# A change to a kernel

A Trainium2 kernel in raw Bass. Each change is traced through the code before it is run; then its result is given, and at the end why.

## The inputs

From the reference program:

~~~python
kernel_name = 'mk_seq_preln_d1_jaxref_r8_549cf1'
_drawn_inputs = setup_inputs
def setup_inputs(seed: int=0):
    np.random.seed(seed)
    _w = jnp.asarray
    def _L0_attn_setup():
        import jax, jax.numpy as jnp
        import numpy as np
        EPS = 1e-05
        HEADS = 16
        DIM_HEAD = 64
        SCALE = DIM_HEAD ** (-0.5)
        def _layernorm(x, g, b):
            mu = jnp.mean(x, axis=-1, keepdims=True)
            var = jnp.var(x, axis=-1, keepdims=True)
            return (x - mu) * jax.lax.rsqrt(var + EPS) * g + b
        key = jax.random.key(seed)
        ks = jax.random.split(key, 4)
        b, n, dim = (2, 256, 128)
        inner = HEADS * DIM_HEAD
        x = jax.random.normal(ks[0], (b, n, dim), dtype=jnp.float32)
        Wq = jax.random.normal(ks[1], (dim, inner), dtype=jnp.float32) * dim ** (-0.5)
        Wkv = jax.random.normal(ks[2], (dim, 2 * DIM_HEAD), dtype=jnp.float32) * dim ** (-0.5)
        Wo = jax.random.normal(ks[3], (inner, dim), dtype=jnp.float32) * inner ** (-0.5)
        return {'x': x, 'ln1_g': jnp.ones((dim,), jnp.float32), 'ln1_b': jnp.zeros((dim,), jnp.float32), 'Wq': Wq, 'Wkv': Wkv, 'Wo': Wo, 'ln2_g': jnp.ones((dim,), jnp.float32), 'ln2_b': jnp.zeros((dim,), jnp.float32)}
    _L0_attn_in = _L0_attn_setup()
    def _L0_ffn_setup():
        import jax, jax.numpy as jnp
        import numpy as np
        H = 128
        F = 512
        E = 8
        TOP_K = 2
        B, S = (1, 256)
        key = jax.random.key(seed)
        k0, k1, k2, k3 = jax.random.split(key, 4)
        hidden_states = jax.random.normal(k0, (B, S, H), dtype=jnp.float32)
        gate_w = jax.random.normal(k1, (E, H), dtype=jnp.float32) * 0.02
        gate_up_w = jax.random.normal(k2, (E, 2 * F, H), dtype=jnp.float32) * 0.02
        down_w = jax.random.normal(k3, (E, H, F), dtype=jnp.float32) * 0.02
        return {'hidden_states': hidden_states, 'gate_w': gate_w, 'gate_up_w': gate_up_w, 'down_w': down_w}
    _L0_ffn_in = _L0_ffn_setup()
    _d = {'L0_attn_x': _L0_attn_in['x'], 'L0_attn_ln1_g': _L0_attn_in['ln1_g'], 'L0_attn_ln1_b': _L0_attn_in['ln1_b'], 'L0_attn_Wq': _L0_attn_in['Wq'], 'L0_attn_Wkv': _L0_attn_in['Wkv'], 'L0_attn_Wo': _L0_attn_in['Wo'], 'L0_attn_ln2_g': _L0_attn_in['ln2_g'], 'L0_attn_ln2_b': _L0_attn_in['ln2_b'], 'L0_ffn_gate_w': _L0_ffn_in['gate_w'], 'L0_ffn_gate_up_w': _L0_ffn_in['gate_up_w'], 'L0_ffn_down_w': _L0_ffn_in['down_w']}
    _x0 = _d['L0_attn_x']
    _d['L0_attn_x'] = jax.random.normal(jax.random.fold_in(jax.random.key(seed), 1), (4, 512, 128), dtype=_x0.dtype)
    del _x0
    return _d
def setup_inputs(seed=0):
    import zlib
    import numpy as np
    out = dict(_drawn_inputs(seed))
    spreads = {'L0_attn_ln1_g': (1.0, 0.2),
     'L0_attn_ln1_b': (0.0, 0.1),
     'L0_attn_ln2_g': (1.0, 0.2),
     'L0_attn_ln2_b': (0.0, 0.1)}
    factors = {'L0_ffn_gate_w': 8.0, 'L0_ffn_gate_up_w': 8.0, 'L0_ffn_down_w': 8.0}
    for name, (base, spread) in spreads.items():
        noise = np.random.default_rng([zlib.crc32(name.encode()), seed]).standard_normal(out[name].shape)
        drawn = base * np.exp(spread * noise) if base else spread * noise
        out[name] = jnp.asarray(drawn.astype(out[name].dtype))
    for name, factor in factors.items():
        out[name] = (out[name] * factor).astype(out[name].dtype)
    return out
~~~

## The kernel

This version passes the check below. Parts that the changes do not touch are left out, as marked.

~~~python
from contextlib import ExitStack
import concourse.bass as bass
from concourse import mybir
F32 = mybir.dt.float32
F32R = mybir.dt.float32r
U32 = mybir.dt.uint32
ALU = mybir.AluOpType
ACT = mybir.ActivationFunctionType
AX_X = mybir.AxisListType.X
P = 128
HEADS = 16
DH = 64
EPS = 1e-5
UH = 8
# ... lines 15 to 21 stand in the diff
    slots, lead = UH * JT, MAX_LEAD
    placed = []
    def place(slot, order, kind, u, a):
        placed.append((slot, order, (kind, u, a)))
    for n, kind in enumerate(IN_STEPS):
        place(FIRST_V_AT if kind in ("V", "VC") else -1000 + n, 4, kind, 0, 0)
        for b in range(1, units // 2):
            place(2 * slots * (b - 1) + IN_AT[n] + (LATER if b == 1 else 0), 4, kind, b, 0)
    for b in range(units // 2 - 1):
        at, lag = (AFTER_AT, 2) if b < units // 2 - 2 else (LATE_AFTER_AT, 0.25)
        for n, kind in enumerate(AFTER_STEPS):
# ... lines 33 to 35 left out
    for pair in range(units * UP):
        u, p = divmod(pair, UP)
        at = (-30, -13, *FIRST_Q_AT)[pair] if pair < 4 else 8 * pair - 19 - lead
# ... lines 39 to 48 left out
    for n, (head, _) in enumerate(shifts(units)):
        place(FIRST_SHIFT_AT[n] if n < 2 else JT * head - lead + 1, 3, "SHIFT", n, 0)
    for u in range(units):
        after = slots * (u + 1)
# ... lines 53 to 69 left out
AFTER_AT = (29, 30, 33, 43, 51, 52, 54, 54, 55, 57, 58, 60, 63, 67, 69, 71, 72, 73)
LATE_AFTER_AT = (29, 30, 33, 41, 45, 47, 48, 48, 49, 50, 52, 53, 54, 55, 56, 58, 59, 60)
# ... lines 72 to 79 left out
FIRST_Q_AT = (-3, 3)
# ... lines 81 to 84 left out
def shifts(units):
    return [(0, 2), (2, 2)] + [(head, 4) for head in range(4, units * UH, 4)]
EXPERTS = 8
# ... lines 88 to 95 stand in the diff
def kernel_body(nc, x, ln1_g, ln1_b, wq, wkv, wo, ln2_g, ln2_b, gate_wT, gate_upT, downT,
                              eye, head_rows, sum_rows, low_parts, lower, out):
    NB, S, D = x.shape
    T = NB * S
    TPB = S // P
    E = gate_wT.shape[1]
    F = gate_upT.shape[2] // 2
    FC = F // P
    UNITS = NB * HEADS // UH
# ... lines 105 to 108 left out
    out_t = out.rearrange("b (p t) d -> b p t d", t=TPB)
    sorted_rows = nc.dram_tensor("sorted_rows", [(E + 1) * T, ROW], F32).ap()
    parts = nc.dram_tensor("parts", [TOP_K * T, P], F32).ap()
# ... lines 112 to 118 stand in the diff
    shift_heads = shifts(UNITS)
    first_heads = [head for head, _ in shift_heads]
    last_unit = UNITS - 1
    with ExitStack() as whole:
        def sb(stack, name, shape, dt=F32):
            return stack.enter_context(nc.sbuf_tensor(name, shape, dt))
        def ps(stack, name, shape):
            return stack.enter_context(nc.psum_tensor(name, shape, F32))
        def sem(name):
            return whole.enter_context(nc.semaphore(name))
# ... lines 129 to 143 left out
        before = sb(whole, "before", [P, P])
        ones = sb(whole, "ones", [P, P])
# ... lines 146 to 164 left out
        place_f = sb(whole, "place_f", [P, TOP_K, TPB])
        place_i = sb(whole, "place_i", [P, TOP_K, TPB], U32)
        more = sb(whole, "more", [P, E])
# ... lines 168 to 180 stand in the diff
        rih = sb(whole, "rih", [P, S], F32R)
        rhl = sb(whole, "rhl", [P, S], F32R)
        low_rows = sb(whole, "low_rows", [P, 1])
# ... lines 184 to 188 left out
        pv_ps = ps(whole, "pv_ps", [P, S])
        sum_ps = ps(whole, "sum_ps", [P, S])
# ... lines 191 to 215 left out
        rows_filled = sem("rows_filled")
        picked_ready = sem("picked_ready")
        rank_mm = sem("rank_mm")
        rank_read = sem("rank_read")
        place_ready = sem("place_ready")
        rows_sent = sem("rows_sent")
# ... lines 222 to 227 stand in the diff
            count["dve"] += 1
            dve.wait_ge(dve_own, count["dve"])
        def link_pool(pool, ins):
            ins.then_inc(pool_own, 1)
            count["pool"] += 1
            pool.wait_ge(pool_own, count["pool"])
# ... lines 234 to 246 left out
        def ln_rsqrt(pool, twice=False):
            scale, add = (1.0 + EPS, EPS * EPS) if twice else (1.0, EPS)
# ... lines 249 to 266 left out
        def after_tensor(pe, kind, b, bank):
# ... lines 268 to 285 left out
            if kind == "RANK":
                pe.wait_ge(picked_ready, b + 1)
                if b == 0:
                    pe.wait_ge(consts_set, 1)
                nc.tensor.matmul(bank[:, 0:TPB * E], before[:, :], picked[:, :, :].rearrange("p t e -> p (t e)"),
# ... lines 291 to 297 stand in the diff
        def after_scalar(act, kind, b, bank):
            if b == LB and kind in ("YT", "YADD", "XNORM"):
                return
            if kind == "YT":
                act.wait_ge(y_turned, b + 1)
                nc.scalar.activation(z[:, :, :], bank[:, :].rearrange("p (t d) -> p t d", d=P),
                                     ACT.Copy).then_inc(z_ready, 1)
            if kind == "YADD":
                ln_apply(act, z, z).then_inc(y_normed, 1)
            if kind == "XNORM":
                if b >= 1:
                    act.wait_ge(x3_turned, b)
                    act.wait_ge(x3_copied, b)
                    act.wait_ge(rows_sent, 16 * TOP_K * TPB * b)
                ln_apply(act, xr[:, 0, :, 0:P], x1[:, b * TPB:(b + 1) * TPB, :]).then_inc(x3_ready, 1)
            if kind == "X3T":
                act.wait_ge(x3_turned, b + 1)
                nc.scalar.activation(x3T[:, :], bank[:, :], ACT.Copy).then_inc(x3T_ready, 1)
                act.wait_ge(x3_ready, b + 1)
                nc.scalar.activation(xr[:, 1, :, 0:P], xr[:, 0, :, 0:P], ACT.Copy).then_inc(x3_copied, 1)
            if kind == "CHOOSE0":
                act.wait_ge(logit_less, b + 1)
                nc.scalar.activation(pr[:, :, :], pr[:, :, :], ACT.Exp).then_inc(prob_exp, 1)
# ... lines 321 to 326 left out
        def after_gpsimd(pool, kind, b):
            if kind in ("YSTAT", "XSTAT"):
                if b == LB:
                    count["ln_pool"] += 1
                    pool.wait_ge(ln_stats, count["ln_pool"])
                    nc.gpsimd.tensor_tensor(rstd[:, :], var_eps[:, :], minus_half[:, :], ALU.pow).then_inc(ln_rstd, 1)
                else:
                    ln_rsqrt(pool)
            if kind == "YADD" and b < LB:
                pool.wait_ge(y_normed, b + 1)
                pool.wait_ge(x1_offset, b + 1)
                tiles = x1[:, b * TPB:(b + 1) * TPB, :]
                link_pool(pool, nc.gpsimd.tensor_tensor(z[:, :, :], z[:, :, :],
                                                        g2[:, :].unsqueeze(1).broadcast_to([P, TPB, P]), ALU.mult))
                nc.gpsimd.tensor_tensor(tiles, tiles, z[:, :, :], ALU.add).then_inc(y_added, 1)
            if kind == "PLACE":
                if b == 0:
                    pool.wait_ge(rows_filled, 16 * FILLS)
                else:
                    pool.wait_ge(rows_sent, 16 * TOP_K * TPB * b)
                link_pool(pool, nc.gpsimd.tensor_copy(xr[:, :, :, P + 1].bitcast(U32), ids[:, b, :, :]))
                pool.wait_ge(place_ready, b + 1)
                pool.wait_ge(x3_copied, b + 1)
        def send_rows(i):
            n, t = divmod(i, TPB)
            nc.gpsimd.indirect_dma_start(
                out=sorted_rows, out_offset=bass.IndirectOffsetOnAxis(ap=place_i[:, n, t:t + 1], axis=0),
                in_=xr[:, n, t, :], in_offset=None, bounds_check=E * T - 1,
                oob_is_err=False).then_inc(rows_sent, 16)
# ... lines 356 to 395 left out
        def after_vector(dve, kind, b, bank):
# ... lines 397 to 451 left out
            if kind == "PLACE":
                dve.wait_ge(rank_mm, b + 1)
                if b == 0:
# ... lines 455 to 461 stand in the diff
                        in1=bank[:, TPB * E:(TPB + 1) * E].unsqueeze(2).broadcast_to([P, E, JS]), op0=ALU.add,
                        op1=ALU.is_lt)
                counted.then_inc(rank_read, 1)
                dve.wait_ge(rank_read, b + 1)
                link(dve, nc.vector.tensor_tensor(of_pick[:, :, :, :], pick[:, :, :, :],
                                                  rank[:, :, :].unsqueeze(1).broadcast_to([P, TOP_K, TPB, E]),
# ... lines 468 to 496 stand in the diff
                link(dve, nc.vector.tensor_tensor(passed[:, 0:count, :], passed[:, 0:count, :],
# ... lines 498 to 516 stand in the diff
            pv_mm raw_ready prob_folded head_sum sum_mm recip_done norm_mm ao_ready
            out_mm""".split()
# ... lines 519 to 532 left out
        def tail_vector(dve, kind, u, a):
# ... lines 534 to 555 left out
        def tail_scalar(act, kind, u, a):
            if kind == "RAW":
                k = u * UP + a
                act.wait_ge(pv_mm, k + 1)
                if k >= RAW_SLOTS:
                    act.wait_ge(ao_ready, k - RAW_SLOTS + 1)
                nc.scalar.activation(raw[:, k % RAW_SLOTS, :], pv_ps[:, :], ACT.Copy).then_inc(raw_ready, 1)
            if kind == "OUT" and (u * UP + a) % PAIRS == PAIRS - 1:
                b = (u * UP + a) // PAIRS
                act.wait_ge(out_mm, PAIRS * (b + 1))
                if b >= 1:
                    act.wait_ge(y_turned, b)
                if b >= 1:
                    act.wait_ge(logit_mm, b)
                nc.scalar.activation(yT[:, :], y_ps[:, :], ACT.Copy).then_inc(y_ready, 1)
# ... lines 571 to 601 left out
        tail_steps = [step for step in steps[last_pv:] if step[0] in ("RAW", "RECIP", "RSPLIT", "NORM", "OUT")]
        assert all(step in tail_steps or step[0] in ("PV", "SUM") for step in steps[last_pv:])
        steps = [step for step in steps if step not in tail_steps]
        with ExitStack() as att:
            q_hl = sb(att, "q_hl", [P, Q_SLOTS, S], F32R)
            q_hm = sb(att, "q_hm", [P, Q_SLOTS, S], F32R)
# ... lines 608 to 620 left out
            wvh = sb(att, "wvh", [P, DH], F32R)
            wvl = sb(att, "wvl", [P, DH], F32R)
            rowmax = sb(att, "rowmax", [P, 2, TPB, 4])
# ... lines 624 to 630 stand in the diff
            hs_raw = prob[:, 1, 1, :].rearrange("p (u n) -> p u n", n=P)
            max_ps = ps(att, "max_ps", [P, 2, S])
# ... lines 633 to 638 stand in the diff
            @block.sync
            def _(sp):
                sp.dma_start(x1[:, 0:TPB, :], x_t[0]).then_inc(x1_in[0], 16)
                for dst, src in ((ident[:, :], eye), (gcol[:, :], ln1_g.rearrange("(p o) -> p o", o=1)),
                                 (bcol[:, :], ln1_b.rearrange("(p o) -> p o", o=1)),
                                 (hs_raw, head_rows), (sumsel[:, :, :], sum_rows), (low_rows[:, :], low_parts)):
                    sp.dma_start(dst, src).then_inc(consts_in, 16)
                sp.dma_start(wk_raw[:, 0:DH], wkv[:, 0:DH]).then_inc(wkv_in, 16)
                sp.dma_start(wk_raw[:, DH:P], wkv[:, 0:DH]).then_inc(wkv_in, 16)
                sp.dma_start(wv_raw, wkv[:, DH:2 * DH]).then_inc(wkv_in, 16)
                sp.dma_start(wq_raw, wq).then_inc(wq_in, 16)
                sp.dma_start(wof[:, :, :], wo.rearrange("(c p) n -> p c n", p=P)).then_inc(wo_in, 16)
                for b in range(1, NB):
                    sp.dma_start(x1[:, b * TPB:(b + 1) * TPB, :], x_t[b]).then_inc(x1_in[b], 16)
                for dst, src in ((g2[:, :], ln2_g.partition_broadcast(P)), (b2[:, :], ln2_b.partition_broadcast(P)),
                                 (gw[:, :], gate_wT), (tri[:, :, :], lower)):
                    sp.dma_start(dst, src).then_inc(consts2_in, 16)
                for kind, u, a in steps:
                    if kind == "SHIFT":
                        head, heads = shift_heads[u]
# ... lines 659 to 675 stand in the diff
                pool.wait_ge(half_set, 1)
                def split(raw_ap, high, low, done):
                    link_pool(pool, nc.gpsimd.tensor_scalar(high, raw_ap, 1.0, 1.0, ALU.mult, ALU.mult))
                    nc.gpsimd.tensor_tensor(low, raw_ap, high.bitcast(F32), ALU.subtract).then_inc(done, 1)
                def set_constants(pool):
                    link_pool(pool, nc.gpsimd.memset(blank[:, :, :], 0.0))
                    nc.gpsimd.memset(blank[:, :, P + 1].bitcast(U32), NOWHERE).then_inc(blank_set, 1)
# ... lines 683 to 741 left out
            def _(dve):
                nc.vector.memset(kly[DH:DH + 1, :, :].bitcast(F32), 1.0).then_inc(ones_set, 1)
                for kind, u, a in steps:
# ... lines 745 to 782 left out
                    if kind == "EXP" and a % JT >= 1 and vector_sums(u * UH + a // JT):
                        head, jt = u * UH + a // JT, a % JT
# ... lines 785 to 798 left out
            def _(act):
                for kind, u, a in steps:
# ... lines 801 to 810 left out
                    if kind == "K":
                        act.wait_ge(k_mm, b + 1)
                        nc.scalar.activation(khh[:, b % 2, :], k_bank(b)[:, :], ACT.Copy).then_inc(kh_ready, 1)
                    if kind == "VC":
                        act.wait_ge(v_mm, b + 1)
                        nc.scalar.activation(v[:, b % 2, :, :], q_ps[:, 0:TPB * DH].rearrange("p (t d) -> p t d", d=DH),
                                             ACT.Copy).then_inc(v_ready, 1)
                    if kind == "SHIFT":
# ... lines 819 to 825 stand in the diff
                        k = u * UP + a
                        act.wait_ge(q_mm, k + 1)
                        if 2 * k >= Q_SLOTS:
                            act.wait_ge(score_mm, (2 * k + 2 - Q_SLOTS) * JT)
                        for hd in range(2):
                            nc.scalar.activation(q_hl[0:DH, (2 * k + hd) % Q_SLOTS, :], q_ps[DH * hd:DH * hd + DH, :],
                                                 ACT.Copy).then_inc(q_hi, 1)
                    if kind == "EXP":
                        k = u * UH * JT + a
                        head, jt = divmod(k, JT)
# ... lines 836 to 852 left out
            def _(pe):
# ... lines 854 to 864 left out
                for kind, u, a in steps:
# ... lines 866 to 904 left out
                    if kind == "SHIFT":
                        head, heads = shift_heads[u]
# ... lines 907 to 913 left out
                    if kind == "EXP":
# ... lines 915 to 917 left out
                            pe.wait_ge(ones_set, 1)
                        if a == 0 and u % 2 == 0:
# ... lines 920 to 926 stand in the diff
                            pe.wait_ge(exp_done, k - 1)
                        keys = slice(jt * P, (jt + 1) * P)
                        slot = k // JT % Q_SLOTS
# ... lines 930 to 934 left out
                    if kind == "PV":
# ... lines 936 to 942 left out
                        for hd in range(2):
                            head = 2 * k + hd
# ... lines 945 to 952 left out
        with ExitStack() as moe:
            GU, DN = 2 * F, FC * P
            wh = sb(moe, "wh", [P, E * GU], F32R)
# ... lines 956 to 994 stand in the diff
                    step = 1
                    if turn in ROW_SENDS:
                        step = 0
                    elif turn >= ROW_SENDS.stop:
# ... lines 999 to 1040 stand in the diff
                    for n in range(TOP_K):
                        sp.dma_start(part_in[:, b, n, :, :], parts[n * T + b * S:n * T + (b + 1) * S, :].rearrange(
                            "(p t) d -> p t d", t=TPB)).then_inc(parts_in[b], 16)
                for b in range(NB):
                    sp.wait_ge(out_ready, b + 1)
                    sp.dma_start(out_t[b], x1[:, b * TPB:(b + 1) * TPB, :]).then_inc(out_sent, 16)
                sp.wait_ge(out_sent, 16 * NB)
            @block2.gpsimd
            def _(pool):
                def send(k):
                    pool.wait_ge(eow_ready, k + 1)
                    nc.gpsimd.indirect_dma_start(
# ... lines 1053 to 1069 stand in the diff
                    for tile in range(results_due(k - 1), results_due(k)):
                        send(tile)
            @block2.vector
            def _(dve):
                def x_low(k):
                    dve.wait_ge(xeh_ready, k + 1)
                    if k >= 2:
                        dve.wait_ge(up_mm, k - 1)
                    nc.vector.tensor_tensor(xel[:, k % 2, :], xt_ps[:, :], xeh[:, k % 2, :].bitcast(F32),
                                            ALU.subtract).then_inc(xel_ready, 1)
                def hidden(k):
                    dve.wait_ge(gelu_done, k + 1)
                    dve.wait_ge(up_mm, k + 1)
                    if k >= 2:
                        dve.wait_ge(ht_mm, k - 1)
                    nc.vector.tensor_tensor(ha[:, k % 2, :], up_ps[:, k % 2, :], gl[:, k % 2, :],
                                            ALU.mult).then_inc(ha_ready, 1)
                def weigh(k):
                    dve.wait_ge(down_mm, k + 1)
                    if k >= EOW:
# ... lines 1090 to 1111 stand in the diff
                    tiles = x1[:, b * TPB:(b + 1) * TPB, :]
                    dve.wait_ge(parts_in[b], 32)
                    link(dve, nc.vector.tensor_tensor(tiles, tiles, part_in[:, b, 0, :, :], ALU.add))
                    nc.vector.tensor_tensor(tiles, tiles, part_in[:, b, 1, :, :], ALU.add).then_inc(out_ready, 1)
            @block2.scalar
            def _(act):
# ... lines 1118 to 1129 stand in the diff
                        act.wait_ge(ha_ready, k - 1)
                    nc.scalar.activation(gl[:, k % 2, :], gate_ps[:, k % 2, :], ACT.Gelu).then_inc(gelu_done, 1)
                def take_turned(k):
                    act.wait_ge(ht_mm, k + 1)
# ... lines 1134 to 1151 stand in the diff
                    if k < NT:
# ... lines 1153 to 1171 stand in the diff
                def turn_hidden(k):
                    pe.wait_ge(ha_ready, k + 1)
                    if k >= 1:
                        pe.wait_ge(ht_ready, k)
                    for c in range(FC):
                        part = slice(c * P, (c + 1) * P)
                        last = nc.tensor.transpose(ht_ps[:, part], ha[:, k % 2, part], ident[:, :])
                    last.then_inc(ht_mm, 1)
                def down(k):
# ... lines 1181 to 1186 stand in the diff
                    last.then_inc(down_mm, 1)
                def between_step(kind):
                    if kind in ("X3T", "LOGIT", "RANK"):
# ... lines 1190 to 1220 stand in the diff
                    if k == 2:
# ... lines 1222 to 1229 stand in the diff
    head_rows = np.zeros((P, UP, P), np.float32)
    for i in range(UH):
        for part in range(2):
# ... lines 1233 to 1237 left out
    for rest in (0, 2):
# ... lines 1239 to 1268 left out
~~~

## The check

Each version is built for the chip and then run in the instruction-level simulator with its race detector on. The run must end, and the outputs must be finite and agree with the reference within bounds. A version can fail by a data race, a semaphore race, a deadlock, NaN or inf, wrong values, a read of memory that it has not written, or a refusal by the build. The simulator fills memory that was never written with NaN and refuses most reads of bytes that still belong to an earlier tile.

## Change 1, to the kernel above

~~~diff
--- before.py
+++ after.py
@@ -15,7 +15,7 @@
 UP = UH // 2
 JT = 4
 TOP_K = 2
-Q_SLOTS = 12
+Q_SLOTS = 10
 SUM_SLOTS = 6
 RAW_SLOTS = 5
 def attention_schedule(units):
@@ -88,8 +88,10 @@
 SLOT = P
 ROW = P + 2
 NOWHERE = 1 << 20
-FIRST_TILES = 17
-EARLY_WEIGHTS = 6
+LIST_TILES = (9, 8)
+FIRST_TILES = sum(LIST_TILES)
+RAW_TILES = LIST_TILES[0]
+EARLY_ROWS = 2
 EARLY_SENDS = 4
 AFTER_STEPS = ("YT", "YSTAT", "YADD", "XSTAT", "XNORM", "X3T", "LOGIT", "CHOOSE0", "CHOOSE1", "CHOOSE2",
                "CHOOSE3", "CHOOSE4", "CHOOSE5", "RANK", "PLACE", "LIST0", "LIST1", "LIST2")
@@ -112,7 +114,8 @@
     NT = (TOP_K * T + E * (SLOT - 1)) // SLOT
     REST = NT - FIRST_TILES
     JS = T // SLOT
-    assert FIRST_TILES * SLOT < TOP_K * (NB - 1) * S - E * (SLOT - 1) + SLOT
+    for count, batches in ((LIST_TILES[0], NB - 2), (FIRST_TILES, NB - 1)):
+        assert count * SLOT < TOP_K * batches * S - E * (SLOT - 1) + SLOT
     LB = NB - 1
     FILLS = (E + 1) * T // S
     steps = attention_schedule(UNITS)
@@ -168,13 +171,14 @@
         more_upto = sb(whole, "more_upto", [P, E])
         begun = sb(whole, "begun", [P, E + 1])
         turned_from = sb(whole, "turned_from", [P, E])
+        taken = sb(whole, "taken", [P, E])
         passed = sb(whole, "passed", [P, REST, E])
         tile_e = sb(whole, "tile_e", [P, REST])
         tile_j = sb(whole, "tile_j", [P, REST])
         tile_at = sb(whole, "tile_at", [P, 2, NT], U32)
         steps_more = sb(whole, "steps_more", [P, E, JS])
-        raw_early = sb(whole, "raw_early", [P, EARLY_WEIGHTS * 2 * F])
-        raw_w = [raw_early[:, n * 2 * F:(n + 1) * 2 * F] for n in range(EARLY_WEIGHTS)]
+        raw_w = sb(whole, "raw_w", [P, E * 2 * F])
+        xs_early = sb(whole, "xs_early", [P, EARLY_ROWS, ROW])
         psums = sb(whole, "psums", [P, SUM_SLOTS, S])
         sumsel = sb(whole, "sumsel", [P, 3, 32])
         headsel = sb(whole, "headsel", [P, UP, P], F32R)
@@ -222,6 +226,7 @@
         tiles_ready = sem("tiles_ready")
         w_in = [sem(f"w_in{e}") for e in range(E)]
         down_mm = sem("down_mm")
+        xs_in = [sem(f"xs_in{k}") for k in range(NT)]
         count = {"dve": 0, "pool": 0, "ln": 0, "ln_pool": 0, "ln_dve": 0}
         def link(dve, ins):
             ins.then_inc(dve_own, 1)
@@ -291,7 +296,7 @@
                                  start=True, stop=False)
                 last = nc.tensor.matmul(bank[:, 0:TPB * E], ones[:, :],
                                         upto[:, 0:TPB, :].rearrange("p t e -> p (t e)"), start=False, stop=True)
-                if b >= LB - 1:
+                if b >= LB - 2:
                     last = nc.tensor.matmul(bank[:, TPB * E:(TPB + 1) * E], ones[:, :], upto[:, TPB, :], start=True,
                                             stop=True)
                 last.then_inc(rank_mm, 1)
@@ -455,7 +460,7 @@
                     dve.wait_ge(consts_set, 1)
                 counted = nc.vector.tensor_tensor(rank[:, :, :], bank[:, 0:TPB * E].rearrange("p (t e) -> p t e", e=E),
                                                   bases[:, :].unsqueeze(1).broadcast_to([P, TPB, E]), ALU.add)
-                if b >= LB - 1:
+                if b >= LB - 2:
                     link(dve, counted)
                     counted = nc.vector.scalar_tensor_tensor(
                         out=steps_more[:, :, :], in0=steps_of[:, :, :], scalar=float(SLOT - 1 if b < LB else 0),
@@ -468,29 +473,30 @@
                                                   ALU.mult))
                 link(dve, nc.vector.tensor_reduce(place_f[:, :, :], of_pick[:, :, :, :], AX_X, ALU.add))
                 nc.vector.tensor_copy(place_i[:, :, :], place_f[:, :, :]).then_inc(place_ready, 1)
-            if kind in ("LIST0", "LIST1", "LIST2") and b >= LB - 1:
-                list_tiles(dve, kind, b == LB)
-        def list_tiles(dve, kind, rest):
-            count = REST if rest else FIRST_TILES
+            if kind in ("LIST0", "LIST1", "LIST2") and b >= LB - 2:
+                list_tiles(dve, kind, b - (LB - 2))
+        def list_tiles(dve, kind, n):
+            first = sum(LIST_TILES[:n])
+            rest = n == len(LIST_TILES)
+            count = REST if rest else LIST_TILES[n]
             links = [P, count, E]
             if kind == "LIST0":
                 link(dve, nc.vector.tensor_reduce(more[:, :], steps_more[:, :, :], AX_X, ALU.add))
-                if rest:
+                if n:
                     link(dve, nc.vector.tensor_tensor(more[:, :], more[:, :], begun[:, 0:E], ALU.subtract))
                 other = more[:, :].unsqueeze(1).broadcast_to([P, E, E])
                 link(dve, nc.vector.tensor_tensor(cmp[:, 0, :, :], other, tri[:, :, :], ALU.mult))
                 link(dve, nc.vector.tensor_reduce(more_upto[:, :], cmp[:, 0, :, :], AX_X, ALU.add))
                 if not rest:
-                    link(dve, nc.vector.tensor_scalar(turned_from[:, :], more_upto[:, :], -1.0, float(FIRST_TILES), ALU.mult,
-                                                      ALU.add))
-                    link(dve, nc.vector.scalar_tensor_tensor(out=begun[:, 0:E], in0=turned_from[:, :], scalar=0.0,
+                    link(dve, nc.vector.tensor_scalar(taken[:, :], more_upto[:, :], -1.0, float(count), ALU.mult, ALU.add))
+                    link(dve, nc.vector.scalar_tensor_tensor(out=taken[:, :], in0=taken[:, :], scalar=0.0,
                                                              in1=more[:, :], op0=ALU.max, op1=ALU.min))
                 link(dve, nc.vector.tensor_tensor(more_upto[:, :], more_upto[:, :], more[:, :], ALU.add))
             if kind == "LIST1":
                 link(dve, nc.vector.tensor_tensor(passed[:, 0:count, :], more_upto[:, :].unsqueeze(1).broadcast_to(links),
                                                   places[:, 0:count].unsqueeze(2).broadcast_to(links), ALU.is_le))
                 link(dve, nc.vector.tensor_reduce(tile_e[:, 0:count], passed[:, 0:count, :], AX_X, ALU.add))
-                if rest:
+                if n:
                     link(dve, nc.vector.tensor_tensor(turned_from[:, :], begun[:, 1:E + 1], begun[:, 0:E], ALU.subtract))
                     link(dve, nc.vector.tensor_tensor(more[:, :], more[:, :], turned_from[:, :], ALU.subtract))
             if kind == "LIST2":
@@ -498,19 +504,24 @@
                                                   more[:, :].unsqueeze(1).broadcast_to(links), ALU.mult))
                 link(dve, nc.vector.tensor_reduce(tile_j[:, 0:count], passed[:, 0:count, :], AX_X, ALU.add))
                 link(dve, nc.vector.tensor_tensor(tile_j[:, 0:count], places[:, 0:count], tile_j[:, 0:count], ALU.subtract))
-                if rest:
+                if n:
                     link(dve, nc.vector.tensor_tensor(tile_j[:, 0:count], tile_j[:, 0:count],
                                                       begun[:, 0:1].broadcast_to([P, count]), ALU.add))
+                if not rest:
+                    link(dve, nc.vector.tensor_tensor(begun[:, 0:E], begun[:, 0:E], taken[:, :], ALU.add))
                 link(dve, nc.vector.tensor_scalar(tile_j[:, 0:count], tile_j[:, 0:count], float(JS - 1), float(SLOT), ALU.min,
                                                   ALU.mult))
                 link(dve, nc.vector.scalar_tensor_tensor(out=tile_j[:, 0:count], in0=tile_e[:, 0:count], scalar=float(T),
                                                          in1=tile_j[:, 0:count], op0=ALU.mult, op1=ALU.add))
                 link(dve, nc.vector.tensor_scalar(tile_e[:, 0:count], tile_e[:, 0:count], float(E - 1), None, ALU.min))
-                at = slice(FIRST_TILES, NT) if rest else slice(0, FIRST_TILES)
+                at = slice(first, first + count)
                 nc.vector.tensor_copy(tile_at[:, 0, at], tile_e[:, 0:count])
                 nc.vector.tensor_copy(tile_at[:, 1, at], tile_j[:, 0:count]).then_inc(tiles_ready, 1)
         def load_gate_up(sp, e):
-            sp.dma_start(raw_w[e][:, 0:2 * F], gate_upT[e]).then_inc(w_in[e], 16)
+            sp.dma_start(raw_w[:, e * 2 * F:(e + 1) * 2 * F], gate_upT[e]).then_inc(w_in[e], 16)
+        def load_rows(sp, k, dst):
+            at = sp.value_load(tile_at[0:1, 1, k:k + 1], min_val=0, max_val=(E + 1) * T - SLOT)
+            sp.dma_start(dst, sorted_rows[bass.ds(at, SLOT), :]).then_inc(xs_in[k], 16)
         names = """wkv_in wq_in wo_in ones_set wkv_split wq_split headsel_set
             x_turned xnT_sb xh_ready xl_ready k_mm kh_ready kl_ready v_mm v_ready
             q_mm q_hi q_lo q_top max_mm max_done shift_mm mrow_ready score_mm exp_done
@@ -624,7 +635,7 @@
             mrow = sb(att, "mrow", [4, 2, S], F32R)
             prob = sb(att, "prob", [P, 4, JT, S])
             fold = sb(att, "fold", [P, 2, S])
-            blank = sb(att, "blank", [P, TPB, ROW])
+            blank = raw_w[:, 0:TPB * ROW].rearrange("p (t c) -> p t c", c=ROW)
             wq_raw = prob[:, 0, 0:2, :].rearrange("p a s -> p (a s)")
             wk_raw = prob[:, 1, 0, 0:P]
             wv_raw = prob[:, 1, 0, P:P + DH]
@@ -633,6 +644,8 @@
             s_ps = ps(att, "s_ps", [P, 2, S])
             blank_set = sem("blank_set")
             mrow_in = [sem(f"mrow_in{n}") for n in range(2)]
+            def rows_came(eng, n):
+                eng.wait_ge(mrow_in[n % 2], 16 * sum(heads // 2 for _, heads in shift_heads[n % 2:n + 1:2]))
             def k_bank(b):
                 return pv_ps if b == 0 else q_ps
             block = att.enter_context(nc.Block())
@@ -659,17 +672,23 @@
                         sp.wait_ge(mrow_ready, u + 1)
                         if head >= Q_SLOTS:
                             sp.wait_ge(score_mm, (head + heads - Q_SLOTS) * JT)
-                        slot = head % Q_SLOTS
-                        sp.dma_start(q_hm[DH:DH + 1, slot:slot + heads, :].bitcast(F32),
-                                     mrow[0:heads, u % 2, :].bitcast(F32)).then_inc(mrow_in[u % 2], 16)
+                        for h in range(0, heads, 2):
+                            slot = (head + h) % Q_SLOTS
+                            sp.dma_start(q_hm[DH:DH + 1, slot:slot + 2, :].bitcast(F32),
+                                         mrow[h:h + 2, u % 2, :].bitcast(F32)).then_inc(mrow_in[u % 2], 16)
                         if u == 0:
                             sp.wait_ge(blank_set, 1)
                         for n in range(4 * u, min(4 * u + 4, FILLS)):
                             sp.dma_start(sorted_rows[n * S:(n + 1) * S, :].rearrange("(p r) c -> p r c", r=TPB),
                                          blank[:, :, :]).then_inc(rows_filled, 16)
                     if kind == "V" and u == NB - 1:
-                        for e in range(EARLY_WEIGHTS):
+                        sp.wait_ge(rows_filled, 16 * FILLS)
+                        for e in range(E):
                             load_gate_up(sp, e)
+                sp.wait_ge(tiles_ready, 1)
+                sp.wait_ge(rows_sent, 16 * TOP_K * TPB * (LB - 1))
+                for k in range(EARLY_ROWS):
+                    load_rows(sp, k, xs_early[:, k, :])
             @block.gpsimd
             def _(pool):
                 nc.gpsimd.memset(minus_half[:, :], -0.5).then_inc(half_set, 1)
@@ -819,7 +838,7 @@
                         heads = shift_heads[u][1]
                         act.wait_ge(shift_mm, u + 1)
                         if u >= 2:
-                            act.wait_ge(mrow_in[u % 2], 16 * (u // 2))
+                            rows_came(act, u - 2)
                         nc.scalar.activation(mrow[0:heads, u % 2, :], q_ps[0:heads, :], ACT.Copy,
                                              scale=-1.0).then_inc(mrow_ready, 1)
                     if kind == "QHI":
@@ -920,7 +939,7 @@
                             pe.wait_ge(kl_ready, b + 1)
                         if jt == 0 and k // JT in first_heads:
                             n = first_heads.index(k // JT)
-                            pe.wait_ge(mrow_in[n % 2], 16 * (n // 2 + 1))
+                            rows_came(pe, n)
                         if a % (2 * JT) == 0:
                             pe.wait_ge(q_top, u * UP + i // 2 + 1)
                         if k >= 2:
@@ -956,39 +975,46 @@
             wl = sb(moe, "wl", [P, E * GU], F32R)
             wd = sb(moe, "wd", [P, E * DN])
             EOW = 16
-            xs_first = sb(moe, "xs_first", [P, FIRST_TILES, ROW])
+            xs_first = sb(moe, "xs_first", [P, FIRST_TILES - EARLY_ROWS, ROW])
             xeh = sb(moe, "xeh", [P, 2, P], F32R)
             xel = sb(moe, "xel", [P, 2, P], F32R)
+            xe = sb(moe, "xe", [P, 2, P])
             gl = sb(moe, "gl", [P, 2, F])
             ha = sb(moe, "ha", [P, 2, F])
             ht = sb(moe, "ht", [P, 2, F])
-            raw_w.extend(sb(moe, f"raw_w{n}", [P, GU])[:, :] for n in range(EARLY_WEIGHTS, E))
+            spare = sb(moe, "spare", [P, 1])
             xs_rest = psums[:, :, :].rearrange("p k c -> p (k c)")[:, 0:REST * ROW].rearrange("p (k c) -> p k c", c=ROW)
             eow = raw[:, :, :].rearrange("p k c -> p (k c)")[:, 0:EOW * P].rearrange("p (k c) -> p k c", c=P)
-            part_in = raw_early[:, 0:NB * TOP_K * S].rearrange("p (b n t d) -> p b n t d", b=NB, n=TOP_K, t=TPB)
+            part_in = raw_w[:, 0:NB * TOP_K * S].rearrange("p (b n t d) -> p b n t d", b=NB, n=TOP_K, t=TPB)
             gate_ps = ps(moe, "gate_ps", [P, 2, F])
             up_ps = ps(moe, "up_ps", [P, 2, F])
             ht_ps = q_ps
+            xt_ps = pv_ps[:, 0:P]
             down_ps = sum_ps[:, 0:P]
-            xt_ps = pv_ps[:, 0:P]
             bank = y_ps
             def rows(k):
-                return xs_first[:, k, :] if k < FIRST_TILES else xs_rest[:, k - FIRST_TILES, :]
-            names = """wh_ready wl_ready wd_in xt_mm xeh_ready xel_ready gate_mm up_mm gelu_done ha_ready ht_mm ht_ready
-                eow_ready out_ready out_sent wl_pool""".split()
-            (wh_ready, wl_ready, wd_in, xt_mm, xeh_ready, xel_ready, gate_mm, up_mm, gelu_done, ha_ready, ht_mm, ht_ready,
-             eow_ready, out_ready, out_sent, wl_pool) = [sem(n) for n in names]
-            xs_in = [sem(f"xs_in{k}") for k in range(NT)]
+                if k < EARLY_ROWS:
+                    return xs_early[:, k, :]
+                return xs_first[:, k - EARLY_ROWS, :] if k < FIRST_TILES else xs_rest[:, k - FIRST_TILES, :]
+            names = """wh_ready wd_in xt_mm xeh_ready xel_ready gate_mm up_mm gelu_done ha_ready ht_mm ht_ready
+                eow_ready out_ready out_sent wl_ready""".split()
+            (wh_ready, wd_in, xt_mm, xeh_ready, xel_ready, gate_mm, up_mm, gelu_done, ha_ready, ht_mm, ht_ready,
+             eow_ready, out_ready, out_sent, wl_ready) = [sem(n) for n in names]
             parts_sent = [sem(f"parts_sent{n}") for n in range(EOW)]
             parts_in = [sem(f"parts_in{b}") for b in range(NB)]
-            BETWEEN = {"YADD": 0, "XSTAT": 1, "XNORM": 2, "X3T": 3, "LOGIT": 3, "CHOOSE0": 3, "CHOOSE1": 4, "CHOOSE2": 4, "CHOOSE3": 5,
-                       "CHOOSE4": 5, "RANK": 6, "CHOOSE5": 6, "PLACE": 6, "LIST0": 7, "LIST1": 8, "LIST2": 9}
-            BEFORE = [kind for kind in AFTER_STEPS if kind not in BETWEEN]
-            SEND_AT = 7
+            TAIL = {("NORM", 0): 1, ("NORM", 1): 1, ("OUT", 0): 1, ("NORM", 2): 2, ("OUT", 1): 2, ("NORM", 3): 2, ("OUT", 2): 2,
+                    ("OUT", 3): 3}
+            BETWEEN = {"YT": 3, "YSTAT": 3, "YADD": 4, "XSTAT": 4, "XNORM": 5, "X3T": 5, "LOGIT": 5, "CHOOSE0": 5, "CHOOSE1": 6,
+                       "CHOOSE2": 6, "CHOOSE3": 7, "CHOOSE4": 7, "RANK": 8, "CHOOSE5": 8, "PLACE": 8, "LIST0": 9, "LIST1": 10,
+                       "LIST2": 11}
+            SEND_AT = 9
             ROW_SENDS = range(SEND_AT, SEND_AT + TOP_K * TPB * 2 // 3 + 1)
             assert SEND_AT > BETWEEN["PLACE"] and EOW >= TOP_K * TPB + 4
+            BEHIND = ("YT", "LOGIT")
             def between(k):
-                return [kind for kind in AFTER_STEPS if BETWEEN.get(kind) == k]
+                return [kind for kind in AFTER_STEPS if BETWEEN[kind] == k]
+            def tail(k, kinds):
+                return [step for step in tail_steps if step[0] in kinds and TAIL.get((step[0], step[2]), 0) == k]
             def results_due(k):
                 due = 0
                 for turn in range(3, k + 1):
@@ -999,42 +1025,31 @@
                         step = 1 + (turn - ROW_SENDS.stop) % 2
                     due = min(due + step, turn - 2, NT)
                 return due
-            POOL_LOW = (0, 1, 2, 3)
-            VECTOR_LOW = tuple(e for e in range(E) if e not in POOL_LOW)
-            def low_gate_up(eng, e, done, pieces=1):
+            def low_gate_up(eng, e, pieces=1):
                 eng.wait_ge(wh_ready, e + 1)
                 for n in range(pieces):
-                    part = slice(n * GU // pieces, (n + 1) * GU // pieces)
-                    cols = slice(e * GU + part.start, e * GU + part.stop)
-                    last = eng.tensor_tensor(wl[:, cols], raw_w[e][:, part], wh[:, cols].bitcast(F32), ALU.subtract)
-                last.then_inc(done, 1)
+                    cols = slice(e * GU + n * GU // pieces, e * GU + (n + 1) * GU // pieces)
+                    last = eng.tensor_tensor(wl[:, cols], raw_w[:, cols], wh[:, cols].bitcast(F32), ALU.subtract)
+                last.then_inc(wl_ready, 1)
             def sent(eng, k):
                 eng.wait_ge(parts_sent[k % EOW], 16 * (k // EOW + 1))
             block2 = moe.enter_context(nc.Block())
             @block2.sync
             def _(sp):
-                def load_rows(k):
-                    at = sp.value_load(tile_at[0:1, 1, k:k + 1], min_val=0, max_val=(E + 1) * T - SLOT)
-                    sp.dma_start(rows(k), sorted_rows[bass.ds(at, SLOT), :]).then_inc(xs_in[k], 16)
                 def load_down(e):
                     sp.dma_start(wd[:, e * DN:(e + 1) * DN].rearrange("p (c n) -> p c n", n=P),
                                  downT[e].rearrange("(c p) n -> p c n", p=P)).then_inc(wd_in, 16)
-                for e in range(EARLY_WEIGHTS, E):
-                    load_gate_up(sp, e)
-                for e in range(E // 2):
-                    load_down(e)
-                sp.wait_ge(tiles_ready, 1)
-                sp.wait_ge(rows_sent, 16 * TOP_K * TPB * LB)
-                for k in range(3):
-                    load_rows(k)
-                for e in range(E // 2, E):
-                    load_down(e)
-                for k in range(3, FIRST_TILES):
-                    load_rows(k)
-                sp.wait_ge(tiles_ready, 2)
-                sp.wait_ge(rows_sent, 16 * TOP_K * TPB * NB)
-                for k in range(FIRST_TILES, NT):
-                    load_rows(k)
+                for k in range(EARLY_ROWS, LIST_TILES[0]):
+                    if k - EARLY_ROWS < E // 2:
+                        load_down(2 * (k - EARLY_ROWS))
+                        load_down(2 * (k - EARLY_ROWS) + 1)
+                    load_rows(sp, k, rows(k))
+                for n, batches in ((1, NB - 1), (2, NB)):
+                    first = sum(LIST_TILES[:n])
+                    sp.wait_ge(tiles_ready, n + 1)
+                    sp.wait_ge(rows_sent, 16 * TOP_K * TPB * batches)
+                    for k in range(first, first + LIST_TILES[n] if n == 1 else NT):
+                        load_rows(sp, k, rows(k))
                 for k in range(NT - EOW, NT):
                     sent(sp, k)
                 for b in range(NB):
@@ -1053,17 +1068,15 @@
                         out=parts, out_offset=bass.IndirectOffsetOnAxis(ap=rows(k)[:, P + 1:P + 2].bitcast(U32), axis=0),
                         in_=eow[:, k % EOW, :], in_offset=None, bounds_check=TOP_K * T - 1,
                         oob_is_err=False).then_inc(parts_sent[k % EOW], 16)
-                for i in range(EARLY_SENDS, TOP_K * TPB):
-                    send_rows(i)
-                for e in POOL_LOW:
-                    low_gate_up(pool, e, wl_pool, 2)
-                for kind in BEFORE:
-                    after_gpsimd(pool, kind, LB)
                 for k in range(NT + 3):
+                    if k >= 3:
+                        pool.wait_ge(eow_ready, k - 2)
+                    if EARLY_SENDS + k < TOP_K * TPB:
+                        send_rows(EARLY_SENDS + k)
                     for kind in between(k):
                         after_gpsimd(pool, kind, LB)
-                    if k >= 3:
-                        pool.wait_ge(eow_ready, k - 2)
+                    if k < E:
+                        low_gate_up(pool, k, 2)
                     if k in ROW_SENDS:
                         for i in range((3 * (k - SEND_AT) + 1) // 2, min((3 * (k - SEND_AT) + 4) // 2, TOP_K * TPB)):
                             send_rows(i)
@@ -1090,22 +1103,17 @@
                         sent(dve, k - EOW)
                     nc.vector.tensor_scalar(eow[:, k % EOW, :], down_ps[:, :], rows(k)[:, P:P + 1], None,
                                             ALU.mult).then_inc(eow_ready, 1)
-                for step in tail_steps:
+                for step in tail(0, ("RECIP", "RSPLIT")):
                     tail_vector(dve, *step)
-                for e in VECTOR_LOW[:3]:
-                    low_gate_up(dve, e, wl_ready)
-                for e in VECTOR_LOW[3:]:
-                    low_gate_up(dve, e, wl_ready)
-                x_low(0)
-                for kind in BEFORE:
-                    after_vector(dve, kind, LB, bank)
                 for k in range(NT + 3):
                     if 0 <= k - 3:
                         weigh(k - 3)
-                    if k + 1 < NT:
+                    if RAW_TILES <= k + 1 < NT:
                         x_low(k + 1)
                     if k < NT:
                         hidden(k)
+                    for step in tail(k, ("NORM",)):
+                        tail_vector(dve, *step)
                     for kind in between(k):
                         after_vector(dve, kind, LB, bank)
                 for b in range(NB):
@@ -1118,12 +1126,13 @@
                 def high_weights(e):
                     gate_up = slice(e * GU, (e + 1) * GU)
                     act.wait_ge(w_in[e], 16)
-                    nc.scalar.activation(wh[:, gate_up], raw_w[e][:, 0:GU], ACT.Copy).then_inc(wh_ready, 1)
+                    nc.scalar.activation(wh[:, gate_up], raw_w[:, gate_up], ACT.Copy).then_inc(wh_ready, 1)
                 def x_high(k):
                     act.wait_ge(xt_mm, k + 1)
                     if k >= 2:
                         act.wait_ge(up_mm, k - 1)
-                    nc.scalar.activation(xeh[:, k % 2, :], xt_ps[:, :], ACT.Copy).then_inc(xeh_ready, 1)
+                    nc.scalar.activation((xe if k < RAW_TILES else xeh)[:, k % 2, :], xt_ps[:, :],
+                                         ACT.Copy).then_inc(xeh_ready, 1)
                 def gelu(k):
                     act.wait_ge(gate_mm, k + 1)
                     if k >= 2:
@@ -1134,18 +1143,10 @@
                     if k >= 2:
                         act.wait_ge(down_mm, k - 1)
                     nc.scalar.activation(ht[:, k % 2, :], ht_ps[:, :], ACT.Copy).then_inc(ht_ready, 1)
-                for step in tail_steps:
-                    if step[0] == "RAW":
-                        tail_scalar(act, *step)
-                for e in range(E):
-                    high_weights(e)
-                nc.scalar.activation(gl[:, 0, 0:1], ones[:, 0:1], ACT.Gelu)
-                for step in tail_steps:
-                    if step[0] == "OUT":
-                        tail_scalar(act, *step)
+                for step in tail(0, ("RAW",)):
+                    tail_scalar(act, *step)
                 x_high(0)
-                for kind in BEFORE:
-                    after_scalar(act, kind, LB, bank)
+                nc.scalar.activation(spare[:, :], ones[:, 0:1], ACT.Gelu)
                 for k in range(NT + 3):
                     if k + 1 < NT:
                         x_high(k + 1)
@@ -1153,19 +1154,29 @@
                         gelu(k)
                     if 0 <= k - 1 < NT:
                         take_turned(k - 1)
+                    for step in tail(k, ("OUT",)):
+                        tail_scalar(act, *step)
                     for kind in between(k):
                         after_scalar(act, kind, LB, bank)
+                    if k < E:
+                        high_weights(k)
             @block2.tensor
             def _(pe):
                 def turn_in(k):
+                    if k == 0:
+                        pe.wait_ge(raw_ready, UNITS * UP)
+                    elif k <= RAW_TILES:
+                        pe.wait_ge(xeh_ready, k)
+                    else:
+                        pe.wait_ge(xel_ready, k - RAW_TILES)
                     pe.wait_ge(xs_in[k], 16)
-                    if k >= 1:
-                        pe.wait_ge(xel_ready, k)
                     nc.tensor.transpose(xt_ps[:, :], rows(k)[:, 0:P], ident[:, :]).then_inc(xt_mm, 1)
                 def weights(k, of_each, first, width):
                     return bass.ds(tile_expert[k] * of_each + first, width)
                 def times(dst, k, first):
                     cols = weights(k, GU, first, F)
+                    if k < RAW_TILES:
+                        return nc.tensor.matmul(dst, xe[:, k % 2, :], raw_w[:, cols], start=True, stop=True)
                     nc.tensor.matmul(dst, xeh[:, k % 2, :], wh[:, cols], start=True, stop=False)
                     nc.tensor.matmul(dst, xeh[:, k % 2, :], wl[:, cols], start=False, stop=False)
                     return nc.tensor.matmul(dst, xel[:, k % 2, :], wh[:, cols], start=False, stop=True)
@@ -1181,6 +1192,8 @@
                     pe.wait_ge(ht_ready, k + 1)
                     if k >= 1:
                         pe.wait_ge(eow_ready, k)
+                    else:
+                        pe.wait_ge(ao_ready, UNITS * UP)
                     for c in range(FC):
                         last = nc.tensor.matmul(down_ps[:, :], ht[:, k % 2, c * P:(c + 1) * P],
                                                 wd[:, weights(k, DN, c * P, P)], start=c == 0, stop=c == FC - 1)
@@ -1190,31 +1203,33 @@
                         pe.wait_ge(*after_bank_read({"X3T": "YT", "LOGIT": "X3T", "RANK": "LOGIT"}[kind], LB))
                     after_tensor(pe, kind, LB, bank)
                 tile_expert = []
-                for step in tail_steps:
-                    tail_tensor(pe, *step)
-                pe.wait_ge(raw_ready, UNITS * UP)
                 turn_in(0)
-                for kind in BEFORE:
-                    between_step(kind)
                 for k in range(NT + 2):
                     if k + 1 < NT:
                         turn_in(k + 1)
                     if k < NT:
-                        if k in (0, FIRST_TILES):
-                            pe.wait_ge(tiles_ready, 1 if k == 0 else 2)
+                        if k in (LIST_TILES[0], FIRST_TILES):
+                            pe.wait_ge(tiles_ready, 2 if k < FIRST_TILES else 3)
                         tile_expert.append(pe.value_load(tile_at[0:1, 0, k:k + 1], min_val=0, max_val=E - 1))
                         if k == 0:
-                            pe.wait_ge(wl_ready, len(VECTOR_LOW))
-                            pe.wait_ge(wl_pool, len(POOL_LOW))
-                        pe.wait_ge(xel_ready, k + 1)
+                            for e in range(E):
+                                pe.wait_ge(w_in[e], 16)
+                        if k == RAW_TILES:
+                            pe.wait_ge(wl_ready, E)
+                        if k < RAW_TILES:
+                            pe.wait_ge(xeh_ready, k + 1)
+                        else:
+                            pe.wait_ge(xel_ready, k + 1 - RAW_TILES)
                         if k >= 2:
                             pe.wait_ge(gelu_done, k - 1)
                         times(gate_ps[:, k % 2, :], k, 0).then_inc(gate_mm, 1)
                         if k >= 2:
                             pe.wait_ge(ha_ready, k - 1)
                         times(up_ps[:, k % 2, :], k, F).then_inc(up_mm, 1)
+                    for step in tail(k, ("NORM", "OUT")):
+                        tail_tensor(pe, *step)
                     for kind in between(k):
-                        if kind != "LOGIT":
+                        if kind not in BEHIND:
                             between_step(kind)
                     if 0 <= k - 1 < NT:
                         turn_hidden(k - 1)
@@ -1222,8 +1237,9 @@
                         pe.wait_ge(wd_in, 16 * E)
                     if 0 <= k - 2:
                         down(k - 2)
-                    if "LOGIT" in between(k):
-                        between_step("LOGIT")
+                    for kind in between(k):
+                        if kind in BEHIND:
+                            between_step(kind)
 def constants():
     import numpy as np
     eye = np.eye(P, dtype=np.float32)
~~~

### Trace

1. Inventory, in diff order.
   - `Q_SLOTS` goes from 12 to 10.
   - The tile list becomes `LIST_TILES = (9, 8)` plus a rest list; the asserts follow.
   - `taken`, whole `raw_w` and `xs_early` are new in SBUF.
   - `xs_in` is created earlier.
   - RANK, PLACE and LIST conditions start at `LB - 2`.
   - `list_tiles` takes n and accumulates `begun`.
   - `load_rows` moves out, and `blank` becomes a view of `raw_w`.
   - The mrow DMA is cut into head pairs, with `rows_came` as its count.
   - SP loads 8 weights and 2 row tiles in the first block.
   - In block 2 tiles 0..8 use plain fp32 (`xe`, `raw_w`).
   - The attention tail and batch 3's steps spread over turns. The low weights all go to Pool.

2. Sizes. T = 2048 and NT = (4096+1016)//128 = 39, so REST = 22. The asserts give 9*128 = 1152 < 2048-1016+128 = 1160, and 17*128 = 2176 < 2184. Both hold.

3. Space. The first scope gains 8192+1040+32 bytes and loses 8192 (two slots in each of `q_hl`, `q_hm`) and 2080 (`blank`), so it shrinks. The second gains 9264 in whole tensors plus 1024 for `xe` and a small `spare`, and loses 8192+1040: about 1.1 KiB of growth. The full total cannot be formed from the printed lines.

4. Do pairs wrap inside ten slots? Head 8 with 4 heads gives slots 8..9, then 0..1. All heads are even, so `slot + 2` never exceeds 10. `rows_came(0)` = 16, `rows_came(1)` = 16, and `rows_came(2)` sums 1+2 = 48. ACT waits for n-2 before writing `mrow` again, so SHIFT 2's increments cannot stand in for SHIFT 0's. Each wait names the full count so far.

5. Can fewer slots deadlock? QHI k=5 waits for 8 scores and Q is placed at 21-lead. For general k the wait is for 8k-32 scores against slot 8k-19-lead. This is safe for a lead up to about 13. `MAX_LEAD` is left out. From head 12 on (`head >= Q_SLOTS`) SHIFT waits for 4*head-24 scores at slot 4*head-lead+1, which is looser.

6. `blank` on `raw_w`: could a weight load overtake the fills? There are 36 fills, four per SHIFT, so SHIFT 8 (head 28, slot 112-lead) issues the last. V of batch 3 stands at 128 or more. SP then has `sp.wait_ge(rows_filled, 16 * FILLS)`, and 576 is the full count of those DMAs, which the Trainium skill's DMA page requires before data may be taken as landed. Closed.

7. `list_tiles`, n=0: `more` holds full tiles per expert after batch 1. `taken` = clamp(9 - exclusive prefix, 0, more). LIST2 then does `begun += taken`. For n=1, `more` is reduced by `begun`. `turned_from` in LIST1 still sees the old `begun`, and `tile_j` = place - sum(more) + begun[e]. Only afterwards is `begun` raised. At n=2 the same formula reaches 17..38. The slices 0:9, 9:17 and 17:39 are disjoint, and `tiles_ready` goes 1, 2, 3.

8. Who writes `begun[:, 0:E]` before that first read-modify-write? Previously LIST0 wrote it and only `begun[:, E]` needed an initial zero. Now n=0 reads it. The initialisation is in a left-out part. A memset of the whole tensor serves; one of only the last column would leave a read of memory that it has not written. This stays open.

9. Early row loads. SP waits `tiles_ready` 1 and `rows_sent` 16*8*2 = 256. Batch 2's sends follow its PLACE, which waits for 256 itself, so other increments cannot meet the wait. The tiles are full, so batch 2 scatters into other rows. `xs_early` is a whole tensor and outlives the block.

10. Block 2, turn 0. PE `turn_in(0)` waits `raw_ready` 32 before overwriting `pv_ps`; ACT runs its RAW steps first. Tail RAW 31 waits `ao_ready` 27, before the last unit's NORMs. PE then waits all `w_in`, and `xeh_ready` 1. `xe` and `raw_w` are both F32, as `ht` and `wd` are in `down`, so the operand types match.

11. Turns 1 to 3. PE does NORM and OUT after its gate/up matmuls; DVE does NORM after `hidden(k)`, which needs only those matmuls and ACT's gelu. ACT's `take_turned(k-1)` waits PE, while PE's tail does not wait for ACT's later work. At turn 2 `down(0)` waits `ao_ready` 32, met by DVE in turn 2. This guards `sum_ps` if NORM uses it; the bank is in left-out lines. `weigh(0)` in turn 3 overwrites `raw` slot 0 (pair 30), read in turn 2. At turn 3 OUT 3 gives `out_mm`, ACT copies `yT`, and YT is behind `down(1)` on PE. No cycle.

12. Turn 5: PE issues X3T before `turn_hidden(4)`. Its `x3_ready` comes from DVE after `weigh(2)` and `hidden(5)`, both fed already. ACT copies x3T after `take_turned(4)`; LOGIT stands behind. RANK at turn 8 needs choices that DVE makes in turn 7, after `hidden(7)`. Every kind has a `BETWEEN` key, so the removed `BEFORE` loses no step.

13. Crossing at tile 9. `turn_in(9)` waits `xeh_ready` 9. `turn_in(10)` waits `xel_ready` 1, which is `x_low(9)`, issued in turn 8. `times(9)` waits `xel_ready` 1 and `wl_ready` 8; Pool makes the eighth low part in turn 7, after `eow_ready` 5. ACT's `high_weights(7)` precedes it. Met.

14. Sends. Batch 2's rows 4..7 go out in turns 0..3, so SP's 384 is reached before `turn_in(9)` in turn 8. Batch 3's go out in turns 9..13: 0-1, 2, 3-4, 5, 6-7, eight in all. `turn_in(17)` is in turn 16, and LIST2 is in turn 11. Results: 6 due at turn 8, then steps of 1 and 2 from turn 15, reaching 39 by turn 41. `weigh(19)` in turn 22 needs tile 3, sent long before.

15. `part_in` overlays `raw_w` columns 0..4095. SP loads it after the last 16 results landed, behind every reader: PE tiles 0..8, ACT high parts, Pool low parts. `load_down` covers experts 0..7 at k = 2..5, and `wd_in` still counts 128.

16. Weighing. No printed line gives a fault. Residual risks are `begun`'s first value (E), the unseen space total (H), and NORM's bank (B). The riskiest new access is `load_gate_up` over `blank`, closed by `sp.wait_ge(rows_filled, 16 * FILLS)`. The forecast is a pass.

Verdict before the run: it passes the check (chance of passing: 77 in 100).

### Result

The version passed the check.

## Why change 1 passed

A near version failed with a data race:

~~~text
PsumBankConflict: PSUM bank conflict (core 0): DVE READ(pv_ps) and the earlier PE WRITE(pv_ps) both use PSUM bank 1, partitions 0-31, and nothing orders them: the earlier instruction is PE instruction #1458 and engine DVE is only synchronized with PE instructions through #1457.
Prior Instruction I-7442 :  PE Matmult wait:S[xs_in4]>=16 out=[dt.float32@pv_ps_set:[[512, 128], [1, 128]]] in=[dt.float32@ident_set:[[128, 128], [1, 128]], dt.float32@xs_first_set+260:[[1950, 128], [1, 128]]] start_tensor_calc=True stop_tensor_calc=True is_transpose=True tile_size=(128, 128) tile_position=(0, 0)  update:S[xt_mm]++1
[cut]
~~~

From that version to this one:

~~~diff
--- before.py
+++ after.py
@@ -991,5 +991,5 @@
             ht_ps = q_ps
             xt_ps = pv_ps[:, 0:P]
-            down_ps = pv_ps[:, P:2 * P]
+            down_ps = sum_ps[:, 0:P]
             bank = y_ps
             def rows(k):
@@ -1100,6 +1100,4 @@
                 def weigh(k):
                     dve.wait_ge(down_mm, k + 1)
-                    if k == 0:
-                        dve.wait_ge(ao_ready, UNITS * UP)
                     if k >= EOW:
                         sent(dve, k - EOW)
@@ -1195,4 +1193,6 @@
                     if k >= 1:
                         pe.wait_ge(eow_ready, k)
+                    else:
+                        pe.wait_ge(ao_ready, UNITS * UP)
                     for c in range(FC):
                         last = nc.tensor.matmul(down_ps[:, :], ht[:, k % 2, c * P:(c + 1) * P],
~~~

The easy place to break is the PSUM bank of `down_ps`. `pv_ps` and `sum_ps` are `[P, S]` fp32 with S = 512, so each is one 2 KiB bank. The transposes write `xt_ps = pv_ps[:, 0:P]`. `down_ps = sum_ps[:, 0:P]` keeps the expert result in another bank, so `turn_in` may run while `weigh` reads.

In the near version `down_ps` was `pv_ps[:, P:2 * P]`: other columns, same bank. PE issues `down(0)` at the end of turn 2 and `turn_in(4)` at the start of turn 3. DVE's `weigh(0)` waits `ao_ready` 32 and `down_mm` 1, and neither orders it behind `turn_in(4)`. The message fits: PE #1458 waits `xs_in4`, its offset 260 is row 2 of `xs_first`, tile 4, and DVE is ordered only through #1457, likely the last matmul of `down(0)`; the reader is likely `weigh(0)`. The rule comes from the message and the Trainium skill's PSUM page: two engines must not touch one bank and quadrant together, disjoint columns included.

The return to `sum_ps` meets the attention tail, so `down(0)` now has `pe.wait_ge(ao_ready, UNITS * UP)`, 32. Through `down_mm` this also orders `weigh(0)`, whose `eow` overlays `raw`, replacing the removed DVE wait. Which tail reads use `sum_ps` is left out; dropping that PE wait is not run.

On a chip. No chip run of this version is shown, and a pass in the simulator leaves that open.

The trace in hindsight. The forecast was right. Step 11 came nearest: it read the `ao_ready` 32 wait and the `eow` overlay of `raw`. No step compared the banks of `xt_ps` and `down_ps` across `turn_in(k + 1)` and `weigh`, the pair that raced in the near version.

Step 6 is false: "slot 112-lead"; `JT * head - lead + 1` with head 28 gives 113-lead, still before 128.

Step 11 is false where it says that `hidden(k)` "needs only those matmuls and ACT's gelu": from k = 2 it also has `dve.wait_ge(ht_mm, k - 1)`. PE issues that `turn_hidden(k - 2)` in turn k - 1, before turn k's NORM, so no cycle follows.

Step 5's "safe for a lead up to about 13" guesses at the left-out EXP placement; step 6's "128 or more" rests on left-out `IN_AT`. Steps 8, 11 and 12 lean on left-out lines. The pass settles, for the check, the first value of `begun`, the space total and the bank used by NORM.

To carry over. When a pipelined loop reorders PE work or reassigns PSUM views, compare banks rather than columns for each PE write issued ahead of another engine's read, and check that the first reuse of a bank waits for its previous phase's last reader.
